# A change to a kernel

A Trainium2 kernel in raw Bass. Each change is traced through the code before it is run; then its result is given, and at the end why.

## The inputs

From the reference program:

~~~python
kernel_name = 'mk_seq_postln_d1_jaxref_r8_bd0da1'
_drawn_inputs = setup_inputs
def setup_inputs(seed: int=0):
    np.random.seed(seed)
    _w = jnp.asarray
    def _L0_attn_setup():
        import jax, jax.numpy as jnp
        import numpy as np
        B, T, D, H = (4, 256, 128, 16)
        HD = D // H
        EPS = 1e-05
        NEG = 10000000000.0
        key = jax.random.key(seed)
        k1, k2, k3 = jax.random.split(key, 3)
        return {'target': jax.random.normal(k1, (B, T, D), dtype=jnp.float32), 'w_qkv': jax.random.normal(k2, (D, 3 * D), dtype=jnp.float32) * 0.02, 'w_proj': jax.random.normal(k3, (D, D), dtype=jnp.float32) * (0.02 / np.sqrt(24.0)), 'b_proj': jnp.zeros((D,), dtype=jnp.float32), 'ln_gamma': jnp.ones((D,), dtype=jnp.float32), 'ln_beta': jnp.zeros((D,), dtype=jnp.float32)}
    _L0_attn_in = _L0_attn_setup()
    def _L0_ffn_setup():
        import jax, jax.numpy as jnp
        import numpy as np
        B, S, D, E, F = (2, 128, 128, 14, 256)
        key = jax.random.key(seed)
        k0, k1, k2, k3 = jax.random.split(key, 4)
        h = jax.random.normal(k0, (B, S, D), jnp.float32)
        gate_w = jax.random.normal(k1, (E, D), jnp.float32) * 0.02
        w1 = jax.random.normal(k2, (E, D, F), jnp.float32) * (1.0 / np.sqrt(D).astype(np.float32))
        b1 = jnp.zeros((E, F), jnp.float32)
        w2 = jax.random.normal(k3, (E, F, D), jnp.float32) * (1.0 / np.sqrt(F).astype(np.float32))
        b2 = jnp.zeros((E, D), jnp.float32)
        return {'h': h, 'gate_w': gate_w, 'w1': w1, 'b1': b1, 'w2': w2, 'b2': b2}
    _L0_ffn_in = _L0_ffn_setup()
    _d = {'L0_attn_target': _L0_attn_in['target'], 'L0_attn_w_qkv': _L0_attn_in['w_qkv'], 'L0_attn_w_proj': _L0_attn_in['w_proj'], 'L0_attn_b_proj': _L0_attn_in['b_proj'], 'L0_attn_ln_gamma': _L0_attn_in['ln_gamma'], 'L0_attn_ln_beta': _L0_attn_in['ln_beta'], 'L0_ffn_gate_w': _L0_ffn_in['gate_w'], 'L0_ffn_w1': _L0_ffn_in['w1'], 'L0_ffn_b1': _L0_ffn_in['b1'], 'L0_ffn_w2': _L0_ffn_in['w2'], 'L0_ffn_b2': _L0_ffn_in['b2']}
    _x0 = _d['L0_attn_target']
    _d['L0_attn_target'] = jax.random.normal(jax.random.fold_in(jax.random.key(seed), 1), (16, 256, 128), dtype=_x0.dtype)
    del _x0
    return _d
def setup_inputs(seed=0):
    import zlib
    import numpy as np
    out = dict(_drawn_inputs(seed))
    spreads = {'L0_attn_b_proj': (0.0, 0.1),
     'L0_attn_ln_gamma': (1.0, 0.2),
     'L0_attn_ln_beta': (0.0, 0.1),
     'L0_ffn_b1': (0.0, 0.349),
     'L0_ffn_b2': (0.0, 0.1)}
    factors = {'L0_attn_w_qkv': 8.0, 'L0_attn_w_proj': 8.0}
    for name, (base, spread) in spreads.items():
        noise = np.random.default_rng([zlib.crc32(name.encode()), seed]).standard_normal(out[name].shape)
        drawn = base * np.exp(spread * noise) if base else spread * noise
        out[name] = jnp.asarray(drawn.astype(out[name].dtype))
    for name, factor in factors.items():
        out[name] = (out[name] * factor).astype(out[name].dtype)
    return out
~~~

## The kernel

This version passes the check below. Parts that the changes do not touch are left out, as marked.

~~~python
from contextlib import ExitStack
import concourse.bass as bass
from concourse import mybir
F32 = mybir.dt.float32
BF16 = mybir.dt.bfloat16
U32 = mybir.dt.uint32
I32 = mybir.dt.int32
ALU = mybir.AluOpType
ACT = mybir.ActivationFunctionType
X = mybir.AxisListType.X
P = 128
H = 16
EPS = 1e-5
NEG = -1e30
def after(eng, sem, count):
    if not isinstance(count, int) or count > 0:
        eng.wait_ge(sem, count)
def transformer_layer(nc, x, w_qkv, w_proj, b_proj, ln_gamma, ln_beta, gate_w, w1, b1, w2, b2, out):
    B, T, D = x.shape
    E, _, F = w1.shape
    HD = D // H
    SCALE = float(HD) ** -0.5
    TT = T // P
    NT = B * TT
    FC = F // P
    NP = H // 2
    TILE = P // 2
# ... lines 28 to 33 left out
    XR = 6
# ... lines 35 to 46 left out
    def on(s):
        return not isinstance(s, int) or 0 <= s < B
    def early(t):
        return t < 2
# ... lines 51 to 56 left out
    with ExitStack() as ctx:
        def sb(name, shape, dt=F32):
            return ctx.enter_context(nc.sbuf_tensor(name, shape, dt))
        def ps(name, shape, dt=F32):
            return ctx.enter_context(nc.psum_tensor(name, shape, dt))
        def sem(name):
            return ctx.enter_context(nc.semaphore(name))
# ... lines 64 to 70 left out
        minus_half = sb("minus_half", [P, 4])
        warm = sb("warm", [P, 1])
# ... lines 73 to 81 left out
        AT_B1, AT_B2, AT_W2, SIZE = F, F + FC, F + FC + D, F + FC + D + F
        experts = sb("experts", [P, E * SIZE])
# ... lines 84 to 100 left out
        xT = flat[:, R * TT * H * 32:R * TT * H * 32 + R * T].rearrange("p (r q) -> p r q", r=R)
# ... lines 102 to 134 left out
        x2_all = sb("x2_all", [P, B, TT * D])
# ... lines 136 to 161 left out
        CH = 2 * TT
        NCH = NT // CH
# ... lines 164 to 174 left out
        hT = sb("hT", [P, HR, FC, P])
# ... lines 176 to 179 left out
        clipped = late[:, 0:2 * CH * D].rearrange("p (c i d) -> p c i d", c=2, d=D)
        fin = late[:, 2 * CH * D:(2 + OUT) * CH * D].rearrange("p (c i d) -> p c i d", c=OUT, d=D)
# ... lines 182 to 188 stand in the diff
        M_both = ps("M", [P, 1024])
        M = [M_both[:, 512 * i:512 * i + 512] for i in range(2)]
# ... lines 191 to 193 left out
        acc = [None, O, *(S[i // 2][:, (i % 2) * 512:(i % 2) * 512 + CH * D] for i in range(4)), M[0], G]
        first_acc = (G[:, 0:TT * D], M[1][:, 0:TT * D])
        def prepared(t):
            return (S[t][:, 0:T], S[t][:, 512:512 + 2 * T]) if t < 2 else (G[:, 0:T], G[:, 0:2 * T])
        def projected(t):
            return prepared(t)[1]
        hidden = [S[i // FC][:, (i % FC) * 512:(i % FC) * 512 + P] for i in range(2 * FC)]
        wqk_in = sem("wqk_in")
        weights_in = sem("weights_in")
        experts_in = sem("experts_in")
# ... lines 204 to 207 left out
        warmed = sem("warmed")
# ... lines 209 to 217 left out
        xT_ready = sem("xT_ready")
        xT_copied = sem("xT_copied")
# ... lines 220 to 289 left out
        got_in = [sem(f"got_in{i}") for i in range(NCH)]
        minus_mean_done = sem("minus_mean_done")
        acc_done = sem("acc_done")
        diag_done = sem("diag_done")
        clipped_done = sem("clipped_done")
        x3_done = sem("x3_done")
        x3_last = sem("x3_last")
        negated = sem("negated")
# ... lines 298 to 302 left out
        h_ready = sem("h_ready")
        gelu_done = sem("gelu_done")
# ... lines 305 to 311 stand in the diff
        first_in = sem("first_in")
        fin_last = sem("fin_last")
        def run(eng, body):
            for t in range(B + 6):
                body(t, t % R, t // R)
        def run_tiles(eng, body):
            for s in range(TILES + 5):
# ... lines 319 to 324 stand in the diff
                    if 0 <= c - lag < NCH:
                        stage(c - lag, (half - lag) % 2)
            for c in range(NCH + 4):
                body(c, c % 2)
        M_UNITS = [(1, 0, 2), (1, 2, 2), (0, 0, 4), (1, 4, 2), (1, 6, 2), (0, 4, 4)]
# ... lines 330 to 338 left out
        def wait_apart(eng, sem, count, *more):
            if not isinstance(count, int):
                count = eng.to_reg(count)
            elif count <= 0:
                return
            eng.wait_ge(weights_in, 80)
            for s in (sem, *more):
                eng.wait_ge(s, count)
        def zeroed(stack):
            return stack.rearrange("p h q -> p (h q)").bitcast(U32)
        def scatters(t, u):
            return {3: (0,), 4: (1,), 5: (2,), 6: (3,)}.get(u, ()) if t >= B + 4 else {2: (0,), 3: (1,), 4: (2,), 5: (3,)}.get(u, ())
        def experts_of(eng, turn):
            return eng.value_load(expert_word[0:1, bass.ds(turn, 1)], min_val=0, max_val=(1 << EXPERT_BITS * XR) - 1)
# ... lines 353 to 356 left out
        def _(sp):
# ... lines 358 to 360 left out
                sp.dma_start(xin[:, i], x_tiles[i]).then_inc(x_in[i], 16)
            sp.dma_start(gate_raw[:, :], gate_w).then_inc(weights_in, 16)
# ... lines 363 to 378 stand in the diff
                    sp.dma_start(xin[:, (r + 1) % R], x_tiles[t + 1]).then_inc(x_in[(r + 1) % R], 16)
                if on(t - 3):
                    after(sp, residuals, 2 * (t - 3 - R + 1))
                    sp.dma_start(xres[:, (r - 3) % R], x_tiles[t - 3]).then_inc(xres_in[(r - 3) % R], 16)
                if on(t):
                    after(sp, s_ready, NP * (t + 1 - R))
                    if t < R:
# ... lines 386 to 388 left out
                        for a in range(2):
                            sp.dma_start(k_stack[TILE * a + SHIFT:TILE * a + SHIFT + 2, t],
                                         shift_ones[0:2, None, :].broadcast_to([2, NP, T])).then_inc(stacked[t], 16)
                    else:
                        for a in range(2):
                            sp.dma_start(q_stack[TILE * a + SHIFT:TILE * a + SHIFT + 2, r],
                                         zeros_bf[0:2, None, :].broadcast_to([2, NP, T])).then_inc(stacked[r], 16)
# ... lines 396 to 398 left out
                    for n in (0, 2, 4) if not early(t) else (2,) if t == 0 else ():
# ... lines 400 to 403 left out
                    for n in (1, 5) if not early(t) else ():
# ... lines 405 to 407 left out
                    if not early(t):
                        sp.dma_start(k_stack[3:P:HD, r], part_l[:, r, 1]).then_inc(stacked[r], 16)
                if on(t - 2):
                    sp.wait_ge(shift_copied, t - 1)
# ... lines 412 to 419 stand in the diff
            run(sp, body)
            sp.wait_ge(words_done, 2)
            def blocks_of(i):
                return sp.value_load(block_word[0:1, bass.ds(i, 1)], min_val=0, max_val=(1 << 2 * BLOCK_BITS) - 1)
            first_blocks = [blocks_of(i) for i in range(XR // 2)]
            blocks = [0]
            def load_rows(s, q, turn):
                if is_tile(s):
# ... lines 428 to 431 left out
                    if s == 0:
                        for i in range(R):
                            sp.wait_ge(scattered[i], 16 * 2 * TT * len(range(i, B, R)))
# ... lines 435 to 437 left out
                    sp.dma_start(rows[:, q], sorted_rows[bass.ds(n * P, P)]).then_inc(rows_in[q], 16)
# ... lines 439 to 442 left out
            for c in range(NCH):
                if c >= 2:
                    sp.wait_ge(got_in[c - 2], 32)
                if c == 0:
                    for k in range(2):
                        sp.dma_start(got[k][:, 0:TT], by_chunk[c, k, :, 0:TT]).then_inc(first_in, 16)
                    for k in range(2):
                        sp.dma_start(got[k][:, TT:CH], by_chunk[c, k, :, TT:CH]).then_inc(got_in[c], 16)
                else:
                    for k in range(2):
                        sp.dma_start(got[k][:, bass.ts(c, CH)], by_chunk[c, k]).then_inc(got_in[c], 16)
            def store(c, half):
                wait_apart(sp, fin_done, c + 1)
# ... lines 456 to 459 left out
            for i in range(OUT):
                sp.wait_ge(out_sent[i], 16 * len(range(i, NCH, OUT)))
        @block.gpsimd
        def _(pool):
            pool.memset(ident[:, :], 0.0).then_inc(consts, 1)
            pool.memset(minus_half[:, :], -0.5).then_inc(consts, 1)
# ... lines 466 to 502 left out
            def body(t, r, lap):
                for u in range(NP):
                    if u == 4 and on(t - 5):
                        pool.wait_ge(stats2_done, 2 * TT * (t - 4))
                        pool.tensor_scalar(var_eps2[:, :], moments2[:, :, 1], EPS, None, ALU.add).then_inc(var2_done, 1)
                        pool.tensor_scalar(neg_mean2[:, :], moments2[:, :, 0], -1.0, None, ALU.mult).then_inc(var2_done, 1)
                        pool.wait_ge(var2_done, 2 * (t - 4))
                        pool.tensor_tensor(rstd2[:, :], var_eps2[:, :], minus_half[:, 0:TT], ALU.pow).then_inc(rstd2_done, 1)
                        pool.wait_ge(rstd2_done, t - 4)
                        pool.tensor_tensor(centre2[:, :], neg_mean2[:, :], rstd2[:, :], ALU.mult).then_inc(centred2, 1)
# ... lines 513 to 520 left out
                    if u == 6 and on(t - 4):
                        after(pool, ys_done, t - 4)
                        pool.tensor_tensor(x_beta[:, :, :], xres[:, r], beta_all[:, None, :].broadcast_to([P, TT, D]),
                                           ALU.add).then_inc(residuals, 1)
                    if u == 0 and on(t - 5):
                        pool.wait_ge(stats_done, 2 * TT * (t - 4))
                        after(pool, ys_done, t - 5)
                        pool.tensor_scalar(var_eps[:, :], moments[:, :, 1], EPS, None, ALU.add).then_inc(var_done, 1)
                        pool.wait_ge(var_done, t - 4)
                        pool.tensor_tensor(rstd[:, :], var_eps[:, :], minus_half[:, 0:TT], ALU.pow).then_inc(rstd_done, 1)
                    for n in scatters(t, u) if on(t - 6) else ():
                        q = (r - 6) % R
                        if n == 0:
                            pool.wait_ge(placed, t - 5)
                            pool.wait_ge(x2_twice, t - 5)
# ... lines 536 to 542 stand in the diff
                                                    pad[0:E * PIECES].rearrange("p j d -> p (j d)"), None).then_inc(pieces_sent, 16)
                    if u == (0 if early(t) else 3) and on(t):
                        if t >= R:
# ... lines 546 to 554 left out
                    if u == 5 and on(t - 4):
# ... lines 556 to 558 left out
                        after(pool, y_ready, t - 4)
                        pool.tensor_tensor(x_bproj[:, :, :], xres[:, r], bproj_all[:, None, :].broadcast_to([P, TT, D]),
                                           ALU.add).then_inc(residuals, 1)
            run(pool, body)
            def send(s, q, turn):
                if is_tile(s - 5):
                    slot = (s - 5) % YR
                    pool.wait_ge(y_biased, s - 4)
                    pool.indirect_dma_start(results, bass.IndirectOffsetOnAxis(ap=y_rows[:, slot, D:ROW].bitcast(U32), axis=0),
# ... lines 568 to 594 stand in the diff
                    if on(s):
                        act.wait_ge(s_ready, NP * s + n + 1)
                        after(act, pv_done, 4 * s - 4 + n // 2 + 1)
# ... lines 598 to 604 stand in the diff
                        act.wait_ge(qk_ready, t + 1)
                        if t >= R:
                            act.wait_ge(stacked[r], stack_count(t - R))
                        act.copy(part_h[:, r], projected(t).rearrange("p (w q) -> p w q", w=2)).then_inc(h_split, 1)
                    if u == 0 and on(t) and early(t):
# ... lines 610 to 612 left out
                    if u == (0 if early(t) else 3) and on(t):
                        act.wait_ge(rest_left, t + 1)
                        act.copy(part_m[:, r], rest[:, :, :]).then_inc(m_split, 1)
                    if u == 0 and on(t) and early(t):
# ... lines 617 to 631 left out
                    if u == 5 and on(t - 5):
# ... lines 633 to 635 left out
                        for i in range(TT):
                            last = act.activation(x2[:, (r - 5) % R, 0, i, 0:D], ys[:, i], ACT.Identity, bias=centre2[:, i:i + 1],
                                                  scale=rstd2[:, i:i + 1])
# ... lines 639 to 652 left out
                    if u == 7 and on(t - 5):
                        act.wait_ge(x2_done, t - 4)
                        act.copy(x2[:, (r - 5) % R, 1, :, 0:D], x2[:, (r - 5) % R, 0, :, 0:D]).then_inc(x2_twice, 1)
                        act.copy(x2_all[:, t - 5].rearrange("p (i d) -> p i d", i=TT), x2[:, (r - 5) % R, 0, :, 0:D]).then_inc(x2_kept, 1)
# ... lines 657 to 663 left out
            act.activation(warm[:, :], minus_half[:, 0:1], ACT.Gelu).then_inc(warmed, 1)
            def layers(s, q, turn):
# ... lines 666 to 669 left out
                if is_tile(s - 2):
                    after(act, layer2_done, s - 2 - HR + 1)
                    for f in range(FC):
                        act.wait_ge(h_ready, FC * (s - 2) + f + 1)
                        act.activation(hT[:, (s - 2) % HR, f], hidden[s % 2 * FC + f], ACT.Gelu,
                                       bias=expert_now[:, (s - 2) % XR, AT_B1 + f:AT_B1 + f + 1]).then_inc(gelu_done, 1)
                n = s - XR
                if n == 0:
                    act.wait_ge(wt, 3)
                    act.wait_ge(pv_done, 4 * B)
                    act.wait_ge(v_ready, B)
                    for i in range(R):
                        act.wait_ge(stacked[i], stack_count(B - R + i))
                if 0 <= n < 2 * NT:
                    act.activation(diag[:, n], ident[:, :], ACT.Copy, scale=wgt[:, n // 2, n % 2:n % 2 + 1]).then_inc(diag_done, 1)
            run_tiles(act, layers)
            def finish(c, half):
                act.wait_ge(minus_mean_done, c + 1)
                after(act, out_sent[c % OUT], 16 * (c // OUT))
                for i in range(CH if c < NCH - 1 else TT):
# ... lines 690 to 700 stand in the diff
            dve.memset(ones_bf[:, :], 1.0).then_inc(numbered, 1)
            dve.memset(ones_e[:, :], 1.0).then_inc(numbered, 1)
# ... lines 703 to 705 left out
            dve.wait_ge(xT_ready, 1)
            dve.tensor_copy(xT[:, 0], prepared(0)[0]).then_inc(xT_copied, 1)
# ... lines 708 to 712 left out
            def fold_ident():
                dve.wait_ge(consts, 4)
                for a in range(2):
                    part = slice(TILE * a, TILE * a + TILE)
                    dve.tensor_copy(ident_fold[part, :], ident_bf[part, part]).then_inc(folded, 1)
            def numbers():
                dve.wait_ge(numbered, 2 + E)
                for a in range(2):
                    dve.tensor_scalar(region_bf[TILE * a:TILE * a + TILE, :], expert_no[TILE * a:TILE * a + TILE, :],
                                      float(REGION // P - 1 + 2 * a), None, ALU.mult).then_inc(numbered, 1)
                for q in range(XR):
                    dve.memset(expert_unit[:, q:q + 1], float(1 << EXPERT_BITS * q)).then_inc(numbered, 1)
                for q in range(2):
                    dve.memset(block_unit[:, q:q + 1], float(1 << BLOCK_BITS * q)).then_inc(numbered, 1)
# ... lines 727 to 743 left out
            def place_pieces():
# ... lines 745 to 749 left out
                dve.tensor_scalar(piece_skip[:, :], piece_no[:, :], float(REGION - P), None, ALU.mult).then_inc(pieces_placed, 1)
                dve.wait_ge(pieces_placed, 2)
                dve.wait_ge(numbered, 3 + E + 2 + XR + 2)
                dve.scalar_tensor_tensor(out=piece_first[:, :], in0=tile_no[:, :], scalar=float(PIECE), in1=piece_skip[:, :],
                                         op0=ALU.mult, op1=ALU.add).then_inc(pieces_placed, 1)
            def body(t, r, lap):
                if t == B + 3:
                    place_pieces()
                if t == 0:
                    dve.wait_ge(xT_ready, 2)
                    dve.tensor_copy(xT[:, 1], prepared(1)[0]).then_inc(xT_copied, 1)
                    dve.memset(zeroed(q_stack[:, 1]), 0).then_inc(queries_zeroed[1], 1)
                    fold_ident()
# ... lines 763 to 775 stand in the diff
                    half, g0, ng = M_UNITS[i]
                    dve.wait_ge(m_ready, NM * (t - 2) + i + 1)
                    if i == 0:
                        after(dve, shift_made, t - 4)
                    dve.tensor_reduce(row_max[:, (r - 2) % R, :, g0:g0 + ng, half],
# ... lines 781 to 783 left out
                def invert_sums(i):
                    dve.wait_ge(o_turned, 2 * (t - 4) + i + 1)
                    dve.reciprocal(inv_sum[:, i], turned_heads(i)[:, :, HD]).then_inc(inverted, 1)
                def normalise_heads(i):
                    dve.wait_ge(inverted, 2 * (t - 4) + i + 1)
                    after(dve, on_turned, t - 4)
                    dve.tensor_tensor(heads[:, i].rearrange("p (h d) -> p h d", h=H), turned_heads(i)[:, :, 0:HD],
                                      inv_sum[:, i, :, None].broadcast_to([P, H, HD]), ALU.mult).then_inc(o_normed, 1)
# ... lines 792 to 795 left out
                def number_rows():
                    dve.wait_ge(rank_read, t - 5)
                    n = (r - 6) % R
                    with nc.allow_low_precision("whole numbers"):
                        dve.tensor_reduce(row_no[:, n * 2 * TT:(n + 1) * 2 * TT],
                                          row_chosen[:, :, :, :].rearrange("p i k e -> p (i k) e"), X, ALU.add).then_inc(row_ready, 1)
# ... lines 802 to 804 left out
                if on(t - 6):
                    dve.wait_ge(index_done, TT * (t - 5))
                    dve.tensor_tensor(chosen[:, :, :, :], top_i[:, :, 0:2, None].broadcast_to([P, TT, 2, E]),
                                      expert_no[:, None, None, :].broadcast_to([P, TT, 2, E]), ALU.is_equal).then_inc(chosen_done, 1)
                    dve.wait_ge(chosen_done, t - 5)
                    dve.tensor_tensor(both[:, q, 0:TT], chosen[:, :, 0], chosen[:, :, 1], ALU.add).then_inc(both_done, 1)
# ... lines 811 to 817 left out
                if on(t - 6):
                    dve.wait_ge(rank_ready, t - 5)
                    dve.tensor_tensor(row_chosen[:, :, :, :], chosen[:, :, :, :],
                                      O[:, 0:TT * E].rearrange("p (i e) -> p i e", i=TT)[:, :, None, :].broadcast_to([P, TT, 2, E]),
                                      ALU.mult).then_inc(rank_read, 1)
# ... lines 823 to 825 left out
                    with nc.allow_low_precision("counts are small"):
                        dve.tensor_reduce(seen[1 - q], both[:, q].rearrange("p k e -> p e k"), X, ALU.add).then_inc(seen_done, 1)
                        if t == B + 5:
                            dve.tensor_reduce(seen_wide[:, :, :], both[:, q].rearrange("p k e -> p e k")[:, :, None, :].broadcast_to(
                                [P, E, PIECES, TT + 1]), X, ALU.add).then_inc(seen_widened, 1)
# ... lines 831 to 873 left out
                if on(t - 2):
# ... lines 875 to 879 left out
                    dve.scalar_tensor_tensor(out=shift[:, b, 1], in0=row_max[:, b], scalar=-1.0, in1=shift[:, b, 0],
                                             op0=ALU.mult, op1=ALU.subtract).then_inc(shift_made, 1)
# ... lines 882 to 889 left out
                if on(t - 4):
# ... lines 891 to 893 left out
                    dve.tensor_tensor(y[:, :, :], G[:, 0:T].rearrange("p (i d) -> p i d", i=TT), x_bproj[:, :, :],
                                      ALU.add).then_inc(y_ready, 1)
            run(dve, body)
            dve.wait_ge(counts_ready, 1)
            dve.tensor_scalar(rounded[:, :], G[:, 0:E], float(P - 1), None, ALU.add).then_inc(table, 1)
# ... lines 899 to 903 left out
            dve.tensor_tensor_scan(tiles_end[:, :], ones_e[:, :], tiles[:, :], 0.0, ALU.mult, ALU.add).then_inc(table, 1)
            dve.tensor_scalar(skip[:, :], tiles[:, :], -1.0, float(REGION // P), ALU.mult, ALU.add).then_inc(table, 1)
            dve.wait_ge(top_done, TT * B)
# ... lines 907 to 909 left out
            dve.tensor_tensor(pad_at[0:E * PIECES], O[0:E * PIECES, 0:1], piece_first[0:E * PIECES], ALU.add).then_inc(pad_at_done, 1)
# ... lines 911 to 915 left out
            dve.tensor_tensor(skipped[:, :], ended[:, :], skip[:, :], ALU.mult).then_inc(table, 1)
            dve.tensor_reduce(n_ended[:, :], ended[:, :], X, ALU.add).then_inc(table, 1)
            dve.wait_ge(table, 8)
            dve.tensor_reduce(n_skipped[:, :], skipped[:, :], X, ALU.add).then_inc(table, 1)
            dve.tensor_scalar(tile_f[:, 0:1], n_ended[:, :], float(E - 1), None, ALU.min).then_inc(tile_f_done, 1)
            dve.wait_ge(table, 9)
            dve.tensor_tensor(tile_f[:, 1:2], tile_no[:, :], n_skipped[:, :], ALU.add).then_inc(tile_f_done, 1)
            dve.wait_ge(tile_turned, 1)
            dve.tensor_tensor(expert_part[:, :].rearrange("p (i q) -> p i q", q=XR),
                              G[0:1, 0:LISTED].rearrange("p (i q) -> p i q", q=XR),
                              expert_unit[:, None, :].broadcast_to([1, LISTED // XR, XR]), ALU.mult).then_inc(tile_parts, 1)
            dve.scalar_tensor_tensor(out=block_part[:, :].rearrange("p (i q) -> p i q", q=2),
                                     in0=G[0:1, P:P + LISTED].rearrange("p (i q) -> p i q", q=2), scalar=float(E * (REGION // P)),
                                     in1=block_unit[:, None, :].broadcast_to([1, LISTED // 2, 2]),
                                     op0=ALU.min, op1=ALU.mult).then_inc(tile_parts, 1)
            dve.wait_ge(tile_parts, 2)
            dve.tensor_reduce(expert_sum[:, :], expert_part[:, :].rearrange("p (i q) -> p i q", q=XR), X, ALU.add).then_inc(tile_sums, 1)
            dve.tensor_reduce(block_sum[:, :], block_part[:, :].rearrange("p (i q) -> p i q", q=2), X, ALU.add).then_inc(tile_sums, 1)
# ... lines 934 to 937 left out
            dve.tensor_scalar(esum[:, :], exp2[:, :], 1.0, None, ALU.add).then_inc(wt, 1)
            dve.wait_ge(wt, 1)
            dve.reciprocal(wgt[:, :, 0], esum[:, :]).then_inc(wt, 1)
# ... lines 941 to 947 stand in the diff
                if is_tile(s):
                    if q == 0:
                        word[0] = experts_of(dve, turn)
                    e = expert(word[0], q)
                    after(dve, y_biased, s - XR + 1)
                    dve.tensor_copy(expert_now[:, q], experts[:, bass.ds(e * SIZE, SIZE)]).then_inc(expert_ready, 1)
                if is_tile(s - 1):
                    after(dve, sent[(s - 1) % YR], 16 * ((s - 1) // YR))
# ... lines 956 to 958 left out
                if is_tile(s - 5):
                    dve.wait_ge(layer2_done, s - 4)
                    dve.tensor_tensor(y_rows[:, (s - 5) % YR, 0:D], M[(s - 5) % 2][:, 0:D], expert_now[:, (s - 5) % XR, AT_B2:AT_W2],
                                      ALU.add).then_inc(y_biased, 1)
            run_tiles(dve, layers)
            def clip(c, half):
                after(dve, x3_done, c - 1)
                if c == 0:
                    for i in range(2):
                        dve.wait_ge(acc_done, i + 1)
                        dve.tensor_scalar(clipped[:, half, TT * i:TT * i + TT], first_acc[i].rearrange("p (i d) -> p i d", d=D), 100.0, -100.0,
                                          ALU.min, ALU.max).then_inc(clipped_done, 1)
                else:
# ... lines 972 to 1004 stand in the diff
            def scores(t, r, s, n):
                after(pe, exp_done, NP * s + n - 1)
# ... lines 1007 to 1012 left out
                for half, at, nq in ((0, 0, T), (1, T, P)):
                    for a in range(2):
                        rows = slice(TILE * a, TILE * a + TILE)
                        last = pe.matmul(S[n % 2][:, 512 * a + at:512 * a + at + nq], k_stack[rows, b, n, half * P:half * P + P],
# ... lines 1017 to 1025 left out
            def maxima(t, r, i):
                half, g0, ng = M_UNITS[i]
# ... lines 1028 to 1073 left out
            def turn_x(t, r, lap):
                if on(t - 5):
                    pe.wait_ge(y_ready, t - 4)
                elif t > 2:
                    pe.wait_ge(rest_left, t)
                pe.wait_ge(x_in[r], 16 * (lap + 1))
                for i in range(TT):
                    last = pe.transpose(prepared(t)[0][:, i * P:i * P + P], xin[:, r, i], ident[:, :])
                last.then_inc(xT_ready, 1)
            def project(t, r):
                pe.wait_ge(xT_copied, t + 1)
# ... lines 1085 to 1089 left out
            def body(t, r, lap):
                for u in range(NP):
# ... lines 1092 to 1101 left out
                            last = pe.matmul(M[0][:, T + i * E:T + i * E + E], x2T[:, (r - 5) % R, i * P:i * P + P], gate_t[:, :],
                                             start=True, stop=True)
                        last.then_inc(gate_ready, 1)
# ... lines 1105 to 1116 stand in the diff
                        pe.wait_ge(seen_done, t - 5)
                        if on(t - 4):
                            pe.wait_ge(o_copied, 2 * (t - 4) + 1)
                        q = (t - 6) % 2
                        rank = O[:, 0:TT * E].rearrange("p (i e) -> p i e", i=TT)
                        for i, part in enumerate((region_bf, seen[q])):
                            pe.matmul(rank, ones_bf[:, :], part[:, None, :].broadcast_to([P, TT, E]), start=(i == 0), stop=False,
                                      skip_group_check=True)
                        for i in range(TT - 1):
                            pe.matmul(rank[:, i + 1:TT], ones_bf[:, :], both[:, q, i, None, :].broadcast_to([P, TT - 1 - i, E]),
# ... lines 1127 to 1133 stand in the diff
                    if u == 4 and on(t - 4):
                        pe.wait_ge(o_copied, 2 * (t - 3))
                        if on(t):
# ... lines 1137 to 1140 left out
                    if u == 4 and on(t):
# ... lines 1142 to 1145 left out
                        pe.wait_ge(xT_copied, t + 1)
# ... lines 1147 to 1179 left out
            pe.wait_ge(seen_done, B + 1)
            pe.wait_ge(y_ready, B)
            pe.matmul(G[:, 0:E], ones_bf[:, :], seen[B % 2], start=True, stop=True).then_inc(counts_ready, 1)
            pe.wait_ge(seen_widened, 1)
            pe.matmul(O[0:E * PIECES, 0:1], seen_wide[:, :, :].rearrange("p e j -> p (e j)"), ones_bf[:, 0:1], start=True, stop=True).then_inc(counts_ready, 1)
            pe.wait_ge(tile_f_done, 2)
            for w in range(2):
# ... lines 1187 to 1193 stand in the diff
            def layers(s, q, turn):
                if is_tile(s):
                    pe.wait_ge(rows_in[q], 16 * (turn + 1))
                    after(pe, rows_copied, s - 1)
                    pe.transpose((G, O)[s % 2][:, 0:P], rows[:, q, 0:D], ident[:, :]).then_inc(rows_turned, 1)
                if is_tile(s - 2):
                    pe.wait_ge(rows_copied, s - 1)
                    pe.wait_ge(expert_ready, s - 1)
                    after(pe, gelu_done, FC * (s - 3))
                    for f in range(FC):
                        pe.matmul(hidden[s % 2 * FC + f], expert_now[:, (s - 2) % XR, f * P:f * P + P], rows_t[:, (s - 2) % HR],
                                  start=True, stop=True).then_inc(h_ready, 1)
                if is_tile(s - 4):
                    pe.wait_ge(gelu_done, FC * (s - 3))
# ... lines 1208 to 1214 left out
            pe.wait_ge(x2_kept, B)
            def residual(to, b, nb):
# ... lines 1217 to 1221 left out
            pe.wait_ge(gelu_done, FC * TILES)
# ... lines 1223 to 1228 left out
            for c in range(NCH):
                if c == 2:
                    pe.wait_ge(clipped_done, 1)
                    residual(acc[NCH - 1][:, :], 2 * (NCH - 1), 2)
                for i in range(CH):
# ... lines 1234 to 1236 left out
                    to = acc[c][:, i * D:i * D + D] if c else first_acc[i // TT][:, i % TT * D:i % TT * D + D]
# ... lines 1238 to 1262 left out
~~~

## The check

Each version is built for the chip and then run in the instruction-level simulator with its race detector on. The run must end, and the outputs must be finite and agree with the reference within bounds. A version can fail by a data race, a semaphore race, a deadlock, NaN or inf, wrong values, a read of memory that it has not written, or a refusal by the build. The simulator fills memory that was never written with NaN and refuses most reads of bytes that still belong to an earlier tile.

## Change 1, to the kernel above

~~~diff
--- before.py
+++ after.py
@@ -182,7 +182,8 @@
         minus_mean = sb("minus_mean", [P, 2, CH])
         stats3 = sb("stats3", [P, CH, 6])
         moments3 = sb("moments3", [P, CH, 2])
-        var_eps3 = sb("var_eps3", [P, 2, CH])
+        root3 = sb("root3", [P, 2, CH])
+        eps = sb("eps", [P, 1])
         neg_mean3 = sb("neg_mean3", [P, 2, CH])
         rstd3 = sb("rstd3", [P, 2, CH])
         S = [ps(f"S{i}", [P, 1024]) for i in range(2)]
@@ -305,7 +306,7 @@
         y_biased = sem("y_biased")
         layer2_done = sem("layer2_done")
         moe_aggr = sem("moe_aggr")
-        moe_var = sem("moe_var")
+        moe_root = sem("moe_root")
         moe_rstd = sem("moe_rstd")
         fin_done = sem("fin_done")
         out_sent = [sem(f"out_sent{i}") for i in range(OUT)]
@@ -319,6 +320,8 @@
                 body(s, s % XR, s // XR)
         def x3(c, i):
             return x2_all[:, 2 * c + i // TT, (i % TT) * D:(i % TT) * D + D]
+        def rows_of(c):
+            return x2_all[:, bass.ts(c, 2), :].rearrange("p b (i d) -> p (b i) d", d=D)
         def run_chunks(eng, *stages):
             def body(c, half):
                 for lag, stage in stages:
@@ -363,16 +366,17 @@
             sp.dma_start(wproj[:, :], w_proj).then_inc(weights_in, 16)
             for to, row in ((bproj_all, b_proj), (gamma_all, ln_gamma), (beta_all, ln_beta)):
                 sp.dma_start(to[:, :], row.rearrange("(o d) -> o d", o=1).broadcast_to([P, D])).then_inc(weights_in, 16)
-            def load_experts(t):
-                by_expert = experts[:, :].rearrange("p (e n) -> p e n", e=E)
-                w2_parts = [(by_expert[:, :, AT_W2 + c * D:AT_W2 + c * D + D], w2[:, c * P:c * P + P].rearrange("e f d -> f e d"))
-                            for c in range(FC)]
-                b1_parts = [(by_expert[:, :, AT_B1 + c], b1[:, c * P:c * P + P].rearrange("e f -> f e")) for c in range(FC)]
-                b2_part = (by_expert[:, :, AT_B2:AT_W2], b2.rearrange("(o e) d -> o e d", o=1).broadcast_to([P, E, D]))
-                w1_part = (by_expert[:, :, 0:F], w1.rearrange("e d f -> d e f"))
+            by_expert = experts[:, :].rearrange("p (e n) -> p e n", e=E)
+            def load_expert(e):
                 with nc.allow_non_contiguous_dma(reason="small"):
-                    for to, part in {4: [w1_part], 5: w2_parts, 6: [b2_part, *b1_parts]}[t]:
-                        sp.dma_start(to, part).then_inc(experts_in, 16)
+                    sp.dma_start(by_expert[:, e, 0:F], w1[e]).then_inc(experts_in, 16)
+                    sp.dma_start(by_expert[:, e, AT_W2:AT_W2 + F].rearrange("p (c d) -> p c d", c=FC),
+                                 w2[e].rearrange("(c f) d -> f c d", c=FC)).then_inc(experts_in, 16)
+                    sp.dma_start(by_expert[:, e, AT_B2:AT_W2], b2[e:e + 1].broadcast_to([P, D])).then_inc(experts_in, 16)
+            def load_biases():
+                with nc.allow_non_contiguous_dma(reason="small"):
+                    for c in range(FC):
+                        sp.dma_start(by_expert[:, :, AT_B1 + c], b1[:, c * P:c * P + P].rearrange("e f -> f e")).then_inc(experts_in, 16)
             def body(t, r, lap):
                 if t + 1 >= R and on(t + 1):
                     after(sp, xT_ready, t + 2 - R)
@@ -412,8 +416,10 @@
                     b = (r - 2) % R
                     for w in (0, 1)[t == 2:]:
                         sp.dma_start(q_stack[SHIFT + w:P:TILE, b], shift_t[w * 2 * NP * TT:(w + 1) * 2 * NP * TT, b]).then_inc(shifted, 16)
-                if 4 <= t <= 6:
-                    load_experts(t)
+                if 0 <= t - 4 < E:
+                    load_expert(t - 4)
+                if t == 4 + E:
+                    load_biases()
                 if t == B + 4:
                     sp.wait_ge(iotas, 6)
                     sp.dma_start(sorted_rows[bass.ds(E * REGION, P)], pad[:, 0]).then_inc(padded, 16)
@@ -536,7 +542,7 @@
                             pool.wait_ge(row_ready, t - 5)
                         pool.indirect_dma_start(sorted_rows, bass.IndirectOffsetOnAxis(
                             ap=row_no[:, q * 2 * TT + n:q * 2 * TT + n + 1], axis=0), x2[:, q, n % 2, n // 2], None).then_inc(scattered[q], 16)
-                        if t == B + 5 and n == 2 * TT - 1:
+                        if t == B + 5 and n == 0:
                             pool.wait_ge(pad_at_done, 1)
                             pool.wait_ge(iotas, 6)
                             pool.indirect_dma_start(sorted_rows, bass.IndirectOffsetOnAxis(ap=pad_at[0:E * PIECES, 0:1], axis=0),
@@ -568,27 +574,28 @@
                                             y_rows[:, slot, 0:D], None, bounds_check=2 * N - 1, oob_is_err=False).then_inc(sent[slot], 16)
             run_tiles(pool, send)
             def add_up(c, half):
-                residual = x2_all[:, bass.ts(c, 2), :].rearrange("p b (i d) -> p (b i) d", d=D)
-                first = 0
+                residual = rows_of(c)
+                first, end = 0, CH if c < NCH - 2 else TT
                 if c == 0:
                     pool.wait_ge(clipped_done, 1)
                     pool.tensor_tensor(residual[:, 0:TT], clipped[:, half, 0:TT], residual[:, 0:TT], ALU.add)
                     first = TT
-                end = CH - 1 if c < NCH - 1 else TT
-                pool.wait_ge(clipped_done, c + 2)
-                pool.tensor_tensor(residual[:, first:end], clipped[:, half, first:end], residual[:, first:end], ALU.add).then_inc(x3_done, 1)
-            def invert(c, half):
-                after(pool, fin_done, c - 1)
-                pool.wait_ge(moe_var, c + 1)
-                pool.tensor_tensor(rstd3[:, half], var_eps3[:, half], minus_half[:, :], ALU.pow).then_inc(moe_rstd, 1)
-                wait_apart(pool, moe_rstd, c + 1)
-                pool.wait_ge(negated, c + 1)
-                pool.tensor_tensor(minus_mean[:, half], neg_mean3[:, half], rstd3[:, half], ALU.mult).then_inc(minus_mean_done, 1)
-            run_chunks(pool, (1, add_up), (2, invert))
+                if c < NCH - 1:
+                    pool.wait_ge(clipped_done, c + 2)
+                    pool.tensor_tensor(residual[:, first:end], clipped[:, half, first:end], residual[:, first:end],
+                                       ALU.add).then_inc(x3_done, 1)
+            def scale_mean(c, half):
+                if c < NCH - 2:
+                    after(pool, fin_done, c - 1)
+                    pool.wait_ge(moe_rstd, c + 1)
+                    pool.wait_ge(negated, c + 1)
+                    pool.tensor_tensor(minus_mean[:, half], neg_mean3[:, half], rstd3[:, half], ALU.mult).then_inc(minus_mean_done, 1)
+            run_chunks(pool, (1, add_up), (3, scale_mean))
         @block.scalar
         def _(act):
             act.wait_ge(consts, 4)
             act.activation(warm[:, :], minus_half[:, 0:1], ACT.Exp).then_inc(warmed, 1)
+            act.activation(eps[:, :], minus_half[:, 0:1], ACT.Copy, scale=-2 * EPS).then_inc(warmed, 1)
             def body(t, r, lap):
                 for u in range(NP):
                     s, n = s_unit(t, u)
@@ -598,7 +605,7 @@
                         act.activation(probs[:, n].rearrange("p (a q) -> p a q", a=2),
                                        S[n % 2][:, :].rearrange("p (a q) -> p a q", a=2)[:, :, 0:T + P], ACT.Exp,
                                        scale=SCALE).then_inc(exp_done, 1)
-                    if u == 1 and on(t) and not early(t):
+                    if u == 1 and on(t) and t > 2:
                         act.wait_ge(xT_ready, t + 1)
                         act.copy(xT[:, r], G[:, 0:T]).then_inc(xT_copied, 1)
                     if u == (0 if early(t) else 2) and on(t):
@@ -690,11 +697,13 @@
                     last = act.activation(fin[:, c % OUT, i], x3(c, i), ACT.Identity, bias=minus_mean[:, half, i:i + 1],
                                           scale=rstd3[:, half, i:i + 1])
                 last.then_inc(fin_done, 1)
-            def negate(c, half):
+            def root(c, half):
                 act.wait_ge(moe_aggr, c + 1)
-                after(act, minus_mean_done, c - 1)
-                act.mul(neg_mean3[:, half], moments3[:, :, 0], -1.0).then_inc(negated, 1)
-            run_chunks(act, (2, negate), (3, finish))
+                after(act, moe_rstd, c - 1)
+                act.activation(root3[:, half], moments3[:, :, 1], ACT.Sqrt, bias=eps[:, 0:1]).then_inc(moe_root, 1)
+            act.wait_ge(warmed, 3)
+            act.activation(warm[:, :], eps[:, :], ACT.Sqrt).then_inc(warmed, 1)
+            run_chunks(act, (2, root), (3, finish))
         @block.vector
         def _(dve):
             dve.memset(zeroed(q_stack[:, 0]), 0).then_inc(queries_zeroed[0], 1)
@@ -763,13 +772,15 @@
                     split(t, r)
                     masks_below()
                     keep_values(t, r)
+                    numbers()
                     dve.memset(zeroed(q_stack[:, 2]), 0).then_inc(queries_zeroed[2], 1)
                 if t == 1:
+                    dve.wait_ge(xT_ready, 3)
+                    dve.tensor_copy(xT[:, 2], prepared(2)[0]).then_inc(xT_copied, 1)
                     split(t, r)
                     keep_gate()
                     keep_values(t, r)
                     dve.memset(zeroed(q_stack[:, 3]), 0).then_inc(queries_zeroed[3], 1)
-                    numbers()
                 def reduce(i):
                     if not on(t - 2):
                         return
@@ -941,7 +952,7 @@
             dve.wait_ge(wt, 2)
             dve.tensor_tensor(wgt[:, :, 1], wgt[:, :, 0], exp2[:, :], ALU.mult).then_inc(wt, 1)
             dve.wait_ge(words_done, 2)
-            dve.wait_ge(experts_in, 96)
+            dve.wait_ge(experts_in, 16 * (3 * E + FC))
             dve.wait_ge(pv_done, 4 * B)
             word = [0]
             def layers(s, q, turn):
@@ -972,33 +983,41 @@
                     dve.wait_ge(acc_done, c + 2)
                     dve.tensor_scalar(clipped[:, half], acc[c][:, :].rearrange("p (i d) -> p i d", d=D), 100.0, -100.0,
                                       ALU.min, ALU.max).then_inc(clipped_done, 1)
-                wait_apart(dve, clipped_done, c + 2)
-                for i in range(CH - 1 if c < NCH - 1 else TT, CH):
-                    last = dve.tensor_tensor(x3(c, i), clipped[:, half, i], x3(c, i), ALU.add)
-                last.then_inc(x3_last, 1)
             def measure(c, half):
-                wait_apart(dve, x3_last, c + 1)
-                for i in reversed(range(CH)):
-                    if i == (CH - 2 if c < NCH - 1 else TT - 1):
-                        dve.wait_ge(x3_done, c + 1)
+                residual = rows_of(c)
+                first = CH if c < NCH - 2 else TT if c == NCH - 2 else 0
+                if first < CH:
+                    dve.wait_ge(clipped_done, c + 2)
+                    dve.tensor_tensor(residual[:, first:CH], clipped[:, half, first:CH], residual[:, first:CH], ALU.add).then_inc(x3_last, 1)
+                    dve.wait_ge(x3_last, c - (NCH - 2) + 1)
+                if first > 0:
+                    dve.wait_ge(x3_done, c + 1)
+                for i in range(CH):
                     last = dve.bn_stats(stats3[:, i], x3(c, i))
                 last.then_inc(stats3_done, 1)
                 wait_apart(dve, stats3_done, c + 1)
-                after(dve, negated, c)
+                after(dve, moe_root, c)
                 for i in range(CH):
                     last = dve.bn_aggr(moments3[:, i], stats3[:, i])
                 last.then_inc(moe_aggr, 1)
                 dve.wait_ge(moe_aggr, c + 1)
                 after(dve, minus_mean_done, c - 1)
-                dve.tensor_scalar(var_eps3[:, half], moments3[:, :, 1], EPS, None, ALU.add).then_inc(moe_var, 1)
+                dve.tensor_scalar(neg_mean3[:, half], moments3[:, :, 0], -1.0, None, ALU.mult).then_inc(negated, 1)
+            def invert(c, half):
+                dve.wait_ge(moe_root, c + 1)
+                after(dve, fin_done, c - 1)
+                dve.reciprocal(rstd3[:, half], root3[:, half]).then_inc(moe_rstd, 1)
+                if c >= NCH - 2:
+                    dve.wait_ge(moe_rstd, c + 1)
+                    dve.wait_ge(negated, c + 1)
+                    dve.tensor_tensor(minus_mean[:, half], neg_mean3[:, half], rstd3[:, half], ALU.mult).then_inc(minus_mean_done, 1)
                 if c == NCH - 1:
-                    dve.wait_ge(moe_rstd, c + 1)
                     dve.wait_ge(out_sent[c % OUT], 16 * (c // OUT))
                     for i in range(TT, CH):
                         last = dve.tensor_scalar(fin[:, c % OUT, i], x3(c, i), moments3[:, i, 0:1], rstd3[:, half, i:i + 1],
                                                  ALU.subtract, ALU.mult)
                     last.then_inc(fin_last, 1)
-            run_chunks(dve, (1, clip), (2, measure))
+            run_chunks(dve, (1, clip), (3, invert), (2, measure))
         @block.tensor
         def _(pe):
             pe.wait_ge(consts, 4)
@@ -1105,12 +1124,13 @@
                     if u == 0 and t == 0:
                         turn_x(0, 0, 0)
                         turn_x(1, 1, 0)
-                    if u == 0 and on(t) and early(t):
+                    if u == 0 and t <= 2:
                         project(t, r)
                         if t == 1:
+                            turn_x(2, 2, 0)
                             pe.wait_ge(weights_in, 80)
                             pe.transpose(M[0][:, 0:E], gate_raw[:, :], ident[0:E, 0:E]).then_inc(gate_turned, 1)
-                    if u == 2 and on(t) and not early(t):
+                    if u == 2 and on(t) and t > 2:
                         project(t, r)
                     if u == 1 and on(t - 6):
                         pe.wait_ge(both_done, t - 5)
@@ -1127,7 +1147,7 @@
                                       start=False, stop=False, skip_group_check=True)
                         pe.matmul(rank, earlier[:, :], both[:, q, 0:TT], start=False, stop=True,
                                   skip_group_check=True).then_inc(rank_ready, 1)
-                    if u == 1 and on(t) and not early(t):
+                    if u == 1 and on(t) and t > 2:
                         turn_x(t, r, lap)
                     if u < NM and on(t - 2):
                         maxima(t, r, u)
@@ -1187,7 +1207,7 @@
                 last = pe.transpose(G[0:1, w * P:w * P + P], tile_f[:, w:w + 1], ident[:, :])
             last.then_inc(tile_turned, 1)
             pe.wait_ge(words_done, 2)
-            pe.wait_ge(experts_in, 96)
+            pe.wait_ge(experts_in, 16 * (3 * E + FC))
             pe.wait_ge(o_copied, 2 * B)
             pe.wait_ge(exp_done, NP * B)
             pe.wait_ge(m_reduced, NM * B)
~~~

### Trace

1. The hunks, in order.
 - Buffers: `var_eps3` becomes `root3` [P,2,CH]; `eps` [P,1] is new.
 - `moe_var` becomes `moe_root`.
 - `rows_of(c)` names the residual view of `x2_all`.
 - SP: expert loads are split, one expert per t from t=4, with the biases at t=4+E; the `experts_in` target becomes 16*(3E+FC).
 - Pool: the pad-piece scatter moves from n=3 to n=0 at t=B+5.
 - Pool tail: `add_up` takes whole chunks, half of chunk NCH-2 and none of the last; `scale_mean` replaces `invert`, only for c<NCH-2.
 - ACT: `eps` is written, the xT copy and G turn start at t>2, `root` replaces `negate`, and a Sqrt warm-up is added.
 - DVE: xT[2] is copied at t=1, `numbers()` moves to t=0, and the tail becomes clip, invert, measure.
 - PE: tile 2 is turned at t=1 and projected at t=2, u=0.

2. Sizes: B=16, T=256, TT=2, NT=32, CH=4, NCH=8, E=14, F=256, FC=2. The only SBUF tensor added is `eps`, with 4 bytes of data a partition, so no space sum is needed.

3. Expert loads. `0 <= t - 4 < E` runs t=4..17 with three DMAs each, and t=18 adds FC=2. `run` reaches t=21, so all 44 are issued, and 16*44=704 equals `16 * (3 * E + FC)`. Destination `AT_W2:AT_W2 + F` is 386..641 and SIZE is 642. `w2[e]` as `f c d` is [128,2,128], matching the destination; `w1[e]` is [128,256]; the b2 row is broadcast to [128,128]. Every column has a writer, and the DVE and PE wait for the full total. Closed.

4. Pad scatter at n=0, t=21. It waits `pad_at_done`, which the DVE raises after its whole run. Does the Pool owe the DVE or PE anything at u>3 of t=21? The printed blocks there need on(t-5) or on(t-4), that is 16 or 17, both off; only scatters remain. In the printed lines there is no cycle. The pad scatter was not waiting for completion of the row scatters before either: its printed waits are `pad_at_done` and `iotas`. Whether the pad rows are disjoint from the data rows rests on lines left out.

5. Tile 2 early. `turn_x(2, 2, 0)` writes G[:,0:256] at t=1 after project(1); t>2 is false, so it takes no `rest_left` wait. x_in[2] comes from the initial loads, whose loop bound is left out; the body loads only t+1>=R. DVE at t=1 waits `xT_ready, 3`, and PE reaches that once `xT_copied` is 2, set by the DVE at t=0. project(2) then waits 3 and overwrites G after the copy has read it. ACT raises `xT_copied` from t=3 on, after `xT_ready` 4, which needs rest_left 3 and hence project(2), so the fourth increment follows the third. The two incrementing engines are ordered here.

6. `numbers()` at t=0 waits `numbered, 2 + E`. Two increments come from the DVE's own memsets; the rest belong to lines left out. Nothing printed ties them to DVE work at t=0 or later. No fault shows.

7. ACT warm-up. `eps` is -0.5 times -2e-5, which is 1e-5, after `consts` 4. `warmed` gets Exp, Copy and Gelu, so `wait_ge(warmed, 3)` is met by all three before `eps` is read or `warm` rewritten. The Sqrt bias is a [P,1] operand, legal for ScalarE. The Trainium skill's ScalarE page says loads for a needed function set are placed by the compiler, so switching sets costs only time.

8. Adds. clip(0) raises `clipped_done` twice, each later clip once, hence c+2. Pool adds rows 0..3 for c=0..5 and rows 0..1 for c=6; the DVE adds rows 2..3 of c=6 and all of c=7. `x3_last` waits are 1 and 2. clip(7) waits x3_done 6, which add_up(5) supplies for half 1; clip(6) waits 5 for half 0. Chunk 7 skips `x3_done` because first=0, consistent with the Pool raising it seven times. Every row is added once.

9. Moments and root. `moments3` is single-buffered. bn_aggr(k) waits moe_root k, so root(k-1) has read the variances; the DVE's own read of the means comes earlier on its queue, with a waited stats increment between. root(k) waits moe_rstd k-1, so root3's half has been read by reciprocal(k-2). reciprocal(k) waits fin_done k-1, so finish(k-2) has read rstd3. These close.

10. `minus_mean_done` now has two incrementers: the Pool for chunks 0..5, the DVE for 6 and 7. ACT's `finish` waits `minus_mean_done, c + 1`. Is the DVE's increment for chunk 6 ordered after the Pool's for chunk 5?
 - Pool iteration 7: add_up(6), scale_mean(4). Iteration 8: an empty add_up(7), then scale_mean(5), which waits fin_done 4, moe_rstd 6, negated 6.
 - DVE iteration 8: invert(5) raises moe_rstd to 6, then measure(6) waits x3_done 7, stats, moe_root 6 and `minus_mean_done` 5.
 - DVE iteration 9: invert(6) waits moe_root 7, fin_done 5, moe_rstd 7, negated 7, then multiplies and raises `minus_mean_done`.
 - ACT iteration 8: root(6) first, raising moe_root to 7, then finish(5) waiting `minus_mean_done, 6`.

11. Does any wait of the DVE imply scale_mean(5)? x3_done 7 comes from add_up(6), which precedes it in the Pool queue. fin_done 5 comes from finish(4), implying only five increments. `minus_mean_done` 5 in measure(6) names chunk 4. moe_root 7 is root(6), issued before finish(5), and waits only moe_aggr 7 and moe_rstd 5. None implies it. The wait for 6 in measure(7) stands after invert(6) on the DVE queue, too late.

12. So the sixth increment can be the Pool's for chunk 5 or the DVE's for chunk 6. If the DVE's comes first, finish(5) passes while `minus_mean[:, 1]` still holds chunk 3's values. The overview page of the Trainium skill says engines run in parallel and synchronise only through semaphores, so elapsed time does not close this. In likely timing the Pool's small multiply finishes during measure(6), so values would probably be right, but the ordering is missing on every schedule.

13. Remaining tail. `fin` rows of chunk 7 on the DVE wait moe_rstd 8, and out_sent guards the slot. invert(7) raises `minus_mean_done` behind invert(6) on one queue and finds no new fault.

14. Weighing: the startup and load changes close as far as printed. The unordered pair of incrementers on `minus_mean_done` is present whatever the timing; the stale read of `minus_mean` is its possible consequence. The forecast is a semaphore race at finish(5)'s wait for 6, ahead of a data race on `minus_mean`.

Verdict before the run: it fails with a semaphore race (chance of passing: 9 in 100).

### Result

The version failed with a semaphore race.

~~~text
SemaphoreRace: DVE (I-7502) increments semaphore 229:minus_mean_done from 6 to 7 and is not ordered after Activation (I-4625)'s wait for it >= 6, which can be met by Pool (I-3035) (incremented it to 6) and also by this update: on hardware the wait may pass after either.
~~~

## Trying a fix

Steps 10 to 12 found it: Activation's wait for 6 is `finish(5)`, Pool's sixth increment is `scale_mean(5)`, and DVE's 6 to 7 is `invert(6)`. The DVE must wait for the count `c` before its own multiply, which orders its increments behind Pool's.

~~~diff
--- before.py
+++ after.py
@@ -1011,4 +1011,5 @@
                     dve.wait_ge(moe_rstd, c + 1)
                     dve.wait_ge(negated, c + 1)
+                    dve.wait_ge(minus_mean_done, c)
                     dve.tensor_tensor(minus_mean[:, half], neg_mean3[:, half], rstd3[:, half], ALU.mult).then_inc(minus_mean_done, 1)
                 if c == NCH - 1:
~~~

The DVE's seventh increment now follows the sixth that `finish(5)` counts, and its eighth follows its seventh. No cycle appears: `scale_mean(5)` needs `fin_done` 4, `moe_rstd` 6 and `negated` 6, all supplied without `invert(6)`. No count or buffer changes. The remaining risk is a second fault that the first hid, in the tail or in the startup order where lines are left out; the printed waits there close. Chance of passing: 86 in 100.

The patched version passed the check.

The run confirms that the one added line, `dve.wait_ge(minus_mean_done, c)`, removes the reported race and that no second fault shows; the patched version was not run on a chip. It cures the fault. What it gives up is overlap: the DVE's chunk 6 multiply and `measure(7)` now stand behind Pool's `scale_mean(5)`. "The DVE must wait for the count `c`" is too strong: a separate semaphore would do, and by the rule below so would a wait in `invert(6)` for `fin_done` 6, which `finish(5)` raises after its wait. The wait for `fin_done` 6 was not run.

## Why change 1 failed

For a wait for at least a count, an increment it did not count is safe when ordered after the wait or after the increments that the wait counted. The message applies this rule. Before the change Pool alone raised `minus_mean_done`, so queue order protected the count.

A chip could be harmed: the overview page of the Trainium skill says engines synchronise only through semaphores. With Pool late, `finish(5)` reads chunk 3's values (not run).

The trace in hindsight. Steps 10 to 12 decided it, and they hold: they name the two incrementers and show that the DVE's waits imply no sixth Pool increment. One slip, without effect on the verdict: step 1 lists the G turn under ACT, but `turn_x` is in PE's block; ACT only copies G to `xT`.

Step 4 left the pad rows and step 5 the initial `x_in` loads to left-out lines. The patched version keeps both changes, so the check accepts them there. Step 14's possible stale read of `minus_mean` is gone from the patched version, since the DVE raises the count for chunk 6 only after Pool's increment for chunk 5.

To carry over. When a change hands the last chunks of a counted stage to another engine, check whether the new engine's first increment is ordered after the old engine's last one or after the wait for it; if neither holds, make the new engine wait for the old engine's last count or for something that is raised after that wait, or count the two engines on separate semaphores.
